# A change to a kernel

A Trainium2 kernel in raw Bass. Each change is traced through the code before it is run; then its result is given, and at the end why.

## The inputs

From the reference program:

~~~python
kernel_name = 'mk_metaformer_d1_conv_nhwc256_r4_9af472'
~~~

The reference program's inputs, by name, type and shape:

~~~text
x: float32 [2, 32, 32, 64]
L0_conv_W_prep: float32 [64, 1280]
L0_conv_b_prep: float32 [1280]
L0_conv_intrinsic: float32 [8, 15, 15, 65]
L0_conv_W_fin: float32 [256, 64]
L0_conv_b_fin: float32 [64]
L0_ffn_Wr: float32 [64, 8]
L0_ffn_br: float32 [8]
L0_ffn_ln_g: float32 [8, 64]
L0_ffn_ln_b: float32 [8, 64]
L0_ffn_W1: float32 [8, 64, 256]
L0_ffn_b1: float32 [8, 256]
L0_ffn_W2: float32 [8, 256, 64]
L0_ffn_b2: float32 [8, 64]
~~~

## The kernel

This version passes the check below. Parts that the changes do not touch are left out, as marked.

~~~python
from contextlib import ExitStack
import concourse.bass as bass
from concourse import mybir
F32 = mybir.dt.float32
F32R = mybir.dt.float32r
I32 = mybir.dt.int32
BF16 = mybir.dt.bfloat16
ALU = mybir.AluOpType
ACT = mybir.ActivationFunctionType
AX = mybir.AxisListType
P = 128
C = 64
NH, HD = 8, 32
WH = 8
WT = WH * WH
NW = 32
NPAIR = NW // 2
NG = NPAIR // 4
TOK = NW * WT
SIDE = 2 * WH - 1
NREL = SIDE * SIDE
NE, HID = 8, 256
EPS_C, EPS_T, EPS_S = 1e-6, 1e-5, 1e-5
QN, Q, K_, KM, V = range(5)
LAG = 16
KINDS = [QN, QN, KM, KM, Q, Q]
def key_tile(c, i):
    g, s = divmod(i - 4, 2)
    return g, 2 * (c - 2) + s
def stage_b():
    order = []
    for c in range(4):
        held = 6 if c == 3 else 8
        for tile, numbers in ((True, range(2)), (False, range(4)), (True, range(2, 6)), (False, range(4, held)),
                              (True, range(6, 8)), (False, range(held, 8))):
            order += [(tile, c, i) for i in numbers]
    return order
def make_plan():
    plan = [(("b1",), 3, 1)] + [(("xt", j), (0, 1, 2, 7)[j], 1) for j in range(NG)]
    def prep(c, n):
        return [(("bd", c, n), 4 + n, 1 if c else 2)]
    for n in (0, 2, 1, 3):
        plan += prep(0, n)
    for tile, c, i in stage_b():
        if tile:
            plan += [(("t", 8 * c + i), i % 4, 2 if c < 2 else 1)]
        elif c == 0:
            plan += prep(1 + i // 4, i % 4)
        elif i < 4:
            plan += prep(c + 2, i)
        elif c == 1:
            plan += [(("xc", i - 4), i, 1)]
        else:
            plan += [(("k",) + key_tile(c, i), i, 1)]
    for step in range(LAG + NG * 4 + 2):
        plan += [(u, b, r) for u, b, r in pe_steps(step)]
    return plan
def pe_steps(t):
    s = []
    if t < NPAIR:
        if t == 0:
            s.append((("v", 0), 6, 1))
        s.append((("score", t), t % 2, 1))
        if t + 1 < NPAIR:
            s.append((("v", t + 1), 6, 1))
    if 1 <= t <= NPAIR:
        s.append((("o", t - 1), 2 + (t - 1) % 2, 1))
    if 2 <= t <= NPAIR + 1 and (t - 2) % 4 == 3:
        s.append((("ss", (t - 2) // 4), 4, 1))
    elif 2 <= t <= NPAIR + 1:
        s.append((("ss part", t - 2), 4, 0))
    def late(lag, *uses):
        j, r = divmod(t - lag, 4)
        return [((use[0], j) + use[1:], bank, 1) for use, bank in uses] if r == 0 and 0 <= j < NG else []
    if t < LAG:
        s += late(6, (("st",), 5)) + late(10, (("on", 0), 7), (("on", 1), 5))
    s += late(15, (("lg",), 6)) + late(11, (("y",), 7))
    u = t - LAG
    if 0 <= u < 4 * NG:
        s += [(("h", 4 * u), (4 * u) % 3, 1), (("h", 4 * u + 1), (4 * u + 1) % 3, 1)]
    if t >= LAG:
        s += late(6, (("st",), 5)) + late(10, (("on", 0), 7))
    s += late(17, (("gt",), 6))
    if 1 <= u <= 4 * NG:
        s.append((("e", u - 1), 3 + (u - 1) % 2, 1))
    if t >= LAG:
        s += late(10, (("on", 1), 5))
    s += late(14, (("x2",), 6))
    if 0 <= u < 4 * NG:
        s += [(("h", 4 * u + 2), (4 * u + 2) % 3, 1), (("h", 4 * u + 3), (4 * u + 3) % 3, 1)]
    if 1 <= u <= 4 * NG:
        s.append((("gb", u - 1), 5, 1))
    if 0 <= u < 4 * NG:
        s.append((("e part", u), 3 + u % 2, 0))
    return s + late(LAG + 5, (("out",), 6))
def metaformer_kernel(nc, x, W_prep, b_prep, rel, rel0, W_fin, b_fin, Wr, br, ln_g, ln_b, W1, b1,
                      W2, b2, out):
    before, at_fill, at_drain = {}, {}, {}
    fills, drains = [0] * 8, [0] * 8
    open_part = {}
    for use, bank, readers in make_plan():
# ... lines 102 to 106 left out
        before[use] = (bank, open_part.pop(bank, drains[bank]))
# ... lines 108 to 110 left out
    with ExitStack() as ctx:
        sem = lambda name: ctx.enter_context(nc.semaphore(name))
        bank_filled = [sem(f"bank{b}_filled") for b in range(8)]
        bank_drained = [sem(f"bank{b}_drained") for b in range(8)]
        PS = [ctx.enter_context(nc.psum_tensor(f"PS{b}", [P, 512], F32)) for b in range(8)]
        def filled(*use):
            return bank_filled[at_fill[use][0]], at_fill[use][1]
        def drained(*use):
            return bank_drained[at_drain[use][0]], at_drain[use][1]
        base = 16640
        arena = ctx.enter_context(nc.sbuf_tensor("arena", [P, (229344 - base - 512) // 4], F32))
        cursor = [base]
        def sb(name, shape, dt=F32, at=None):
            size = 2 if dt == BF16 else 4
            for n in shape[1:]:
                size *= n
            size = -(-size // 32) * 32
            where = at if at is not None else cursor
            t = nc.alloc_sbuf_tensor_at(name, shape, dt, offset=where[0])
            where[0] += size
            return t
        XR = sb("XR", [P, NPAIR, C])
        W2s = sb("W2s", [P, 16, C])
        KT = sb("KT", [P, 2, TOK])
        XC = sb("XC", [P, TOK], F32R)
        WVH = sb("WVH", [P, 256], F32R)
        WVL = sb("WVL", [P, 256], F32R)
        WF = sb("WF", [P, 2, C])
        IDN = sb("IDN", [P, P])
        IDB = sb("IDB", [P, P], BF16)
        ONES2 = sb("ONES2", [P, 32])
        SEL = sb("SEL", [24, 4, P], BF16)
        TRI = sb("TRI", [P, NE, NE], BF16)
        BP = sb("BP", [P, 10])
# ... lines 145 to 147 left out
        LNG = sb("LNG", [P, NE])
        BRB = sb("BRB", [P, NE])
        WRs = sb("WRs", [P, NE])
        WRR = sb("WRR", [P, 2, NE], F32R)
        MV = sb("MV", [P, NPAIR, 2])
        RZ = sb("RZ", [P, 3, NG, 4])
        NHALF = sb("NHALF", [P, 32])
        BNS = sb("BNS", [P, 4, 6])
        tn_at = [cursor[0]]
        TN = sb("TN", [P, NPAIR, 4, 2, WT])
        tm_at = [cursor[0]]
        TM = sb("TM", [P, P, WT])
        bd_at = [[cursor[0]], [cursor[0] + 32768]]
        BD = [sb(f"BD{n}", [P, 2, 4, 1024]) for n in range(2)]
        region = cursor[0]
        XN = sb("XN", [P, NPAIR, 2, C], at=tm_at)
        CEN = sb("CEN", [P, P], at=tm_at)
        LNB = sb("LNB", [C, NE], at=tm_at)
        BFB = sb("BFB", [P, C], at=tm_at)
        RB = sb("RB", [NH, NREL], at=tm_at)
        EB = sb("EB", [NH, WH, SIDE, WH], at=tm_at)
        VE = sb("VE", [P, NPAIR], at=tm_at)
        RS = sb("RS", [P, NPAIR], at=tm_at)
        RA = sb("RA", [P, NPAIR], at=tm_at)
        BNX = sb("BNX", [P, NPAIR, 6], at=tm_at)
        WARM = sb("WARM", [P, 1], at=tm_at)
        NB = sb("NB", [P, NPAIR], at=tm_at)
        WS = sb("WS", [P, 1280], at=tm_at)
        REL = sb("REL", [P, 2, 2, NREL], at=tm_at)
        PN = sb("PN", [P, 2, WH, SIDE, WH], at=tm_at)
        W1E = sb("W1E", [C, NE * HID], at=tn_at)
        r_at = [region]
        WHI = sb("WHI", [P, 1024], F32R, at=r_at)
        WLO = sb("WLO", [P, 1024], F32R, at=r_at)
        XS = sb("XS", [P, NW, WT], F32R, at=r_at)
        ab_at = [r_at[0]]
        PM = sb("PM", [P, 2, WH, SIDE, WH], at=r_at)
        BI = sb("BI", [P, 4, WT], at=r_at)
        stg1 = r_at[0] + 4 * 2048
        STG = [sb(f"STG{n}", [P, 2, 1024], at=r_at) for n in range(2)]
        late = [region]
        OR = sb("OR", [P, 8, 4, 2, HD + 1], at=late)
        ON = sb("ON", [P, 4, 2, 4, HD], at=late)
        ONT = sb("ONT", [P, 4, 2, P], at=late)
        VA = sb("VA", [P, 4, 4, 2], at=late)
        VB = sb("VB", [P, 4, 4, 2], at=late)
        RSC = sb("RSC", [P, 4, 4, 2], at=late)
        PX = sb("PX", [P, 4, NE], at=late)
        M1 = sb("M1", [P, 4], at=late)
        AR = sb("AR", [P, 4, NE], at=late)
        G3 = sb("G3", [P, 4, 3, NE], BF16, at=late)
        ab_at[0] = max(ab_at[0], late[0])
        SR = [sb(f"SR{n}", [P, 512], at=ab_at) for n in range(2)]
        SQ = [sb(f"SQ{n}", [P, 512], at=ab_at) for n in range(2)]
        BV = [sb(f"BV{n}", [P, NH, 2, HD + 1], at=ab_at) for n in range(3)]
        assert ab_at[0] <= stg1, (ab_at, stg1)
        SR.append(sb("SR2", [P, 512], at=ab_at))
        rest = [ab_at[0]]
        SSB = sb("SSB", [P, 512], at=rest)
        LG = sb("LG", [P, 4, NE], at=rest)
        PR = sb("PR", [P, 4, NE], at=rest)
        Z = sb("Z", [P, 4, C], at=rest)
        Z2 = sb("Z2", [P, 4, 2, C], at=rest)
        CG = sb("CG", [P, 4, NE, NE], at=rest)
        CE = sb("CE", [P, 4, NE, NE], BF16, at=rest)
        assert rest[0] <= 229344, rest
        W1H = sb("W1H", [P, NE * HID], F32R, at=bd_at[0])
        W1L = sb("W1L", [P, NE * HID], F32R, at=bd_at[0])
        X2 = sb("X2", [P, TOK], F32R, at=bd_at[0])
        W1R = sb("W1R", [P, 4, HID], at=bd_at[0])
        GT = sb("GT", [24, TOK], BF16, at=bd_at[0])
        HR = [sb(f"HR{n}", [P, 512], at=bd_at[1]) for n in range(4)]
        GB = [sb(f"GB{n}", [P, 512], at=bd_at[1]) for n in range(2)]
        AC = [sb(f"AC{n}", [P, 512], at=bd_at[1]) for n in range(2)]
        GM = sb("GM", [P, 512], at=bd_at[1])
        scratch = nc.dram_tensor("bias_rows", [NH, WH, SIDE * WH], F32).ap()
        x_in = [sem(f"x_in{j}") for j in range(NG)]
        wprep_in = sem("wprep_in")
        w1e_in = sem("w1e_in")
        lnb_in = sem("lnb_in")
        b1_in = sem("b1_in")
        reln_in = sem("reln_in")
        relm_in = sem("relm_in")
        rel0_in = sem("rel0_in")
# ... lines 232 to 237 left out
        pool_step = sem("pool_step")
        consts_ready = sem("consts_ready")
        bd_zeroed = sem("bd_zeroed")
        bv_zeroed = sem("bv_zeroed")
        pm_ready = sem("pm_ready")
        pn_ready = sem("pn_ready")
        bias_rows = sem("bias_rows_ready")
        whi_ready = sem("whi_ready")
        wlo_ready = sem("wlo_ready")
        mv_ready = sem("mv_ready")
        rsc_ready = sem("rsc_ready")
        rz_ready = sem("rz_ready")
        wvh_ready = sem("wvh_ready")
        wvl_ready = sem("wvl_ready")
        xchi_ready = sem("xchi_ready")
        bd_in = [sem(f"bd_in{n}") for n in range(2)]
        half_zeroed = sem("half_zeroed")
        first_spread = sem("first_spread")
        rx_ready = sem("rx_ready")
        xn_ready = sem("xn_ready")
        xn2_ready = sem("xn2_ready")
        xhi_ready = sem("xhi_ready")
        sq_ready = sem("sq_ready")
        on_ready = sem("on_ready")
        wrh_ready = sem("wrh_ready")
        wrr_ready = sem("wrr_ready")
        z2_ready = sem("z2_ready")
        x2hi_ready = sem("x2hi_ready")
        arg_ready = sem("arg_ready")
        tanh_ready = sem("tanh_ready")
        g3_ready = sem("g3_ready")
        w1h_ready = sem("w1h_ready")
        w1l_ready = sem("w1l_ready")
        down_done = sem("down_done")
        gate_done = sem("gate_done")
        sq_used = sem("sq_used")
        xb_ready = sem("xb_ready")
        def moved(c):
            return bd_in[c % 2], 4 * 16 * ((c + 1) // 2)
        block = ctx.enter_context(nc.Block())
        @block.sync
        def _(sp):
            for j in range(NG):
                sp.dma_start(XR[:, 4 * j:4 * j + 4, :], x[:, 4 * j:4 * j + 4, :]).then_inc(x_in[j], 16)
            sp.dma_start(W1E[:, :].rearrange("p (e h) -> p e h", e=NE), W1).then_inc(w1e_in, 16)
            sp.dma_start(REL[:, 0, :, :], rel[:, 0, :, :]).then_inc(reln_in, 16)
            sp.dma_start(WS[0:C, :], W_prep).then_inc(wprep_in, 16)
            sp.dma_start(WS[C:P, :], W_prep).then_inc(wprep_in, 16)
            sp.dma_start(B1[:, :], b1).then_inc(b1_in, 16)
            sp.dma_start(REL[:, 1, :, :], rel[:, 1, :, :]).then_inc(relm_in, 16)
            for dst, src in ((BP[:, :], b_prep),
                             (B2[:, :], b2), (LNG[0:C, :], ln_g), (LNG[C:P, :], ln_g),
                             (BFB[:, :], b_fin.partition_broadcast(P)),
                             (BRB[:, :], br.partition_broadcast(P)), (WRs[0:C, :], Wr), (WRs[C:P, :], Wr),
                             (WF[:, :, :], W_fin), (W2s[:, :, :], W2)):
                sp.dma_start(dst, src).then_inc(small_in, 16)
            for c in range(1, 6):
                for n in range(4):
                    sp.wait_ge(*drained("bd", c, n))
                if c == 1:
                    sp.wait_ge(bd_zeroed, 2)
                else:
                    sp.wait_ge(*filled("t", 8 * (c - 2) + 7))
                for h in range(4):
                    r = slice(HD * h, HD * h + HD)
                    sp.dma_start(BD[c % 2][r, :, h, :], STG[c % 2][r, :, :]).then_inc(bd_in[c % 2], 16)
                if c == 1:
# ... lines 305 to 307 left out
                    for g in range(2):
                        for oy in range(WH):
# ... lines 310 to 312 left out
                            sp.dma_start(BI[r0:r0 + WH, :, :], src).then_inc(bias_in, 16)
            sp.wait_ge(*filled("score", NPAIR // 2 - 1))
            for half in range(2):
                if half:
# ... lines 317 to 323 left out
        N_SMALL = 10
        FIRST = 8
        NDVE = 3
        @block.gpsimd
        def _(pool):
            n = [0]
            def step(ins):
                n[0] += 1
                ins.then_inc(pool_step, 1)
                pool.wait_ge(pool_step, n[0])
# ... lines 334 to 359 left out
            pool.wait_ge(xn2_ready, NG - NDVE)
            nc.gpsimd.tensor_tensor(XR[:, :, :], XR[:, :, :], BFB[:, :].unsqueeze(1).to_broadcast([P, NPAIR, C]),
                                    ALU.add).then_inc(xb_ready, 1)
            pool.wait_ge(xb_ready, 1)
            step(pool.memset(ONES2[:, :], 0.0))
            step(pool.memset(ONES2[0:C, 0:1], 1.0))
            step(pool.memset(ONES2[C:P, 1:2], 1.0))
            step(pool.memset(SEL[:, :, :], 0.0))
            sel = SEL[:, :, :].rearrange("k p (d c) -> k p d c", d=2)
            for part in range(3):
                step(pool.affine_select(out=sel, in_=sel, compare_op=ALU.not_equal, fill=1.0, base=-NE * part,
                                        pattern=[[-2, 4], [-1, 2], [0, C]], channel_multiplier=1))
            step(pool.memset(TRI[:, :, :], 1.0))
# ... lines 373 to 382 left out
            G = nc.gpsimd
            for t in range(NPAIR + 12):
                j, r = divmod(t - 6, 4)
                if r == 0 and 0 <= j < NG:
                    pool.wait_ge(*drained("st", j))
                    vb = VB[:, :, :, :].rearrange("p q h g -> p (q h g)")
# ... lines 389 to 394 left out
                j, r = divmod(t - 12, 4)
                if r == 0 and 0 <= j < NG:
                    pool.wait_ge(mv_ready, j + 1)
                    pool.wait_ge(rsc_ready, min(j + 2, NG))
# ... lines 399 to 409 left out
                    pool.wait_ge(rz_ready, 3 * j + 3)
        @block.tensor
        def _(pe):
            def begin(*use):
                bank, count = before[use]
                if count:
                    pe.wait_ge(bank_drained[bank], count)
                return PS[bank]
            def end(ins, *use):
                ins.then_inc(bank_filled[at_fill[use][0]], 1)
            def shift_bias(experts):
                for e in experts:
                    for c in range(2):
                        m = nc.tensor.matmul(PS[3][:, 2 * e + c:2 * e + c + 1],
                                             W1E[:, e * HID + c * P:e * HID + c * P + P],
                                             LNB[:, e:e + 1], start=True, stop=True)
                return m
            pe.wait_ge(w1e_in, 16)
# ... lines 428 to 430 left out
            for j in range(NG):
                if j < NDVE:
                    pe.wait_ge(xn_ready, j + 1)
                else:
                    pe.wait_ge(xn2_ready, j - NDVE + 1)
                ps = begin("xt", j)
                for n in range(4):
                    m = nc.tensor.transpose(ps[:, n * P:n * P + P],
                                            XN[:, 4 * j + n, :, :].rearrange("p d c -> p (d c)"), IDN[:, :])
                end(m, "xt", j)
            def centred(j):
                if j == 0:
                    pe.wait_ge(consts_ready, 2)
                ps = begin("xc", j)
                for n in range(4):
                    m = nc.tensor.matmul(ps[:, n * P:n * P + P],
                                         XN[:, 4 * j + n, :, :].rearrange("p d c -> p (d c)"), CEN[:, :],
                                         start=True, stop=True)
                end(m, "xc", j)
            def keys(g, s):
                ps = begin("k", g, s)
                end(project(ps, K_, g, XS[:, 8 * s:8 * s + 8, :]), "k", g, s)
            def project(ps, kind, g, moving):
                col = kind * 256 + g * P
                nc.tensor.matmul(ps[:, :], WHI[:, col:col + P], moving, start=True, stop=False)
                return nc.tensor.matmul(ps[:, :], WLO[:, col:col + P], moving, start=False, stop=True)
            pe.wait_ge(whi_ready, 1)
            pe.wait_ge(wlo_ready, 1)
            def prep(c, n):
                g, s = divmod(n, 2)
                half = c % 2
                if KINDS[c] == Q:
                    w0 = 16 * half + 8 * s
                    moving = XS[:, w0:w0 + 8, :]
                else:
                    moving = XS[:, 16 * s:16 * s + 16, 32 * half:32 * half + 32]
                ps = begin("bd", c, n)
                end(project(ps, KINDS[c], g, moving), "bd", c, n)
            def pattern(tile):
                c, i = divmod(tile, 8)
                table = PN if c < 2 else PM
                slot = BD[c % 2]
                if tile == 0:
                    pe.wait_ge(first_spread, 2)
                elif tile == FIRST // 4:
                    for n in range(4):
                        pe.wait_ge(*drained("bd", 0, n))
                elif i == 0:
                    pe.wait_ge(*moved(c))
                ps = begin("t", tile)
                for u in range(4):
                    local = 4 * i + u
                    fy, fx = divmod(32 * (c % 2) + local, WH)
                    for g in range(2):
                        rows = table[:, g, fx, WH - 1 - fy:2 * WH - 1 - fy, :].rearrange("p a b -> p (a b)")
                        moving = slot[:, g, :, 32 * local:32 * local + 32]
                        m = nc.tensor.matmul(ps[g * C:g * C + C, u * P:u * P + P], rows, moving,
                                             start=True, stop=True)
                end(m, "t", tile)
            for n in (0, 2, 1, 3):
                if n < 2:
                    pe.wait_ge(*drained("xt", 2 * n))
                    pe.wait_ge(*drained("xt", 2 * n + 1))
                prep(0, n)
            end(shift_bias(range(5, NE)), "b1")
            pe.wait_ge(pn_ready, 1)
            for tile, c, i in stage_b():
                if tile:
                    if (c, i) == (2, 0):
                        pe.wait_ge(pm_ready, WH)
                    pattern(8 * c + i)
                elif c == 0:
                    prep(1 + i // 4, i % 4)
                elif i < 4:
                    prep(c + 2, i)
                elif c == 1:
                    centred(i - 4)
                else:
                    keys(*key_tile(c, i))
            def values(t):
                ps = begin("v", t)
                nc.tensor.matmul(ps[:, 0:256], XC[:, t * P:t * P + P], WVH[:, :], start=True, stop=False)
                end(nc.tensor.matmul(ps[:, 0:256], XC[:, t * P:t * P + P], WVL[:, :], start=False, stop=True), "v", t)
            def score(t):
                if t == 0:
                    pe.wait_ge(*drained("t", 31))
                    pe.wait_ge(*moved(4))
                if t % 4 == 0:
                    for g in range(2):
                        pe.wait_ge(*drained("k", g, t // 4))
                if t == NPAIR // 2:
                    pe.wait_ge(*moved(5))
                slot = BD[t // (NPAIR // 2)]
                ps = begin("score", t)
                for h in range(4):
                    pair = TM[:, h * NW + 2 * t:h * NW + 2 * t + 2, :].rearrange("p w i -> p (w i)")
                    nc.tensor.matmul(ps[:, h * P:h * P + P], pair, IDN[:, :], start=(h == 0), stop=False,
                                     is_transpose=True, skip_group_check=True)
                for g in range(2):
                    for w in range(2):
                        lo = (2 * t + w) * WT
                        lq = lo % 1024
                        dst = ps[w * C:w * C + C, :].rearrange("p (h g o) -> p h g o", h=4, g=2)[:, :, g, :]
                        m = nc.tensor.matmul(dst, KT[:, g, lo:lo + WT], slot[:, g, :, lq:lq + WT],
                                             start=False, stop=True, skip_group_check=True)
                end(m, "score", t)
            def weighted(t):
                pe.wait_ge(*drained("score", t))
                pe.wait_ge(*drained("v", t))
                ps = begin("o", t)
                for h in range(4):
                    for g in range(2):
                        dst = ps[g * C:g * C + C, h * 66:h * 66 + 66]
                        m = nc.tensor.matmul(dst, SR[t % 3][:, (2 * h + g) * C:(2 * h + g) * C + C],
                                             BV[t % 3][:, 4 * g + h, :, :].rearrange("p w d -> p (w d)"),
                                             start=True, stop=True)
                end(m, "o", t)
            def squares(t):
                q = t % 4
                pe.wait_ge(sq_ready, t + 1)
                last = q == 3
                ps = begin("ss", t // 4) if last else begin("ss part", t)
                m = nc.tensor.matmul(ps[32 * q:32 * q + 32, :], ONES2[:, :], SQ[t % 2][:, :], start=True, stop=True)
                m.then_inc(bank_filled[4] if last else sq_used, 1)
            def hidden(n):
                u, r = divmod(n, 4)
                j, ep = divmod(u, 4)
                c, d = divmod(r, 2)
                col = (2 * ep + d) * HID + c * P
                ps = begin("h", n)
                nc.tensor.matmul(ps[:, :], W1H[:, col:col + P], X2[:, j * 512:j * 512 + 512], start=True, stop=False)
                end(nc.tensor.matmul(ps[:, :], W1L[:, col:col + P], X2[:, j * 512:j * 512 + 512],
                                     start=False, stop=True), "h", n)
            def down(u, c):
                ep = u % 4
                pe.wait_ge(*drained("h", 4 * u + 2 * c))
                pe.wait_ge(*drained("h", 4 * u + 2 * c + 1))
                ps = begin("e part", u) if c == 0 else PS[before[("e", u)][0]]
                for d in range(2):
                    m = nc.tensor.matmul(ps[d * C:d * C + C, :], W2s[:, 2 * (2 * ep + d) + c, :],
                                         HR[(2 * c + d) % 4][:, :], start=(c == 0), stop=(c == 1),
                                         skip_group_check=True)
                m.then_inc(down_done if c == 0 else bank_filled[before[("e", u)][0]], 1)
            for t in range(LAG + 4 * NG + 2):
                for use, _, _ in pe_steps(t):
                    kind, a = use[0], use[1]
                    if kind == "v":
                        if a == 0:
                            pe.wait_ge(wvh_ready, 1)
                            pe.wait_ge(wvl_ready, 1)
                            pe.wait_ge(*drained("xc", NG - 1))
                        values(a)
                    elif kind == "score":
                        score(a)
                    elif kind == "o":
                        if a < 3:
                            pe.wait_ge(bv_zeroed, a + 1)
                        weighted(a)
                    elif kind == "ss part":
                        if a == 0:
                            pe.wait_ge(consts_ready, 3)
                        squares(a)
                    elif kind == "ss":
                        squares(4 * a + 3)
                    elif kind == "st":
                        pe.wait_ge(*drained("ss", a))
                        ps = begin("st", a)
                        for h in range(4):
                            m = nc.tensor.transpose(ps[:, h * P:h * P + P], SSB[:, h * P:h * P + P], IDN[:, :])
                        end(m, "st", a)
                    elif kind == "on":
                        half = use[2]
                        pe.wait_ge(on_ready, 4 * a + 2 * half + 2)
                        ps = begin("on", a, half)
                        for q in range(2):
                            for w in range(2):
                                m = nc.tensor.transpose(ps[:, (2 * q + w) * P:(2 * q + w) * P + P],
                                                        ON[:, 2 * half + q, w, :, :].rearrange("p h d -> p (h d)"),
                                                        IDN[:, :])
                        end(m, "on", a, half)
                    elif kind == "y":
                        if a == 0:
                            pe.wait_ge(small_in, 16 * N_SMALL)
                        pe.wait_ge(*drained("on", a, 1))
                        ps = begin("y", a)
                        for q in range(4):
                            for g in range(2):
                                m = nc.tensor.matmul(ps[:, q * C:q * C + C], ONT[:, q, g, :], WF[:, g, :],
                                                     start=(g == 0), stop=(g == 1))
                        end(m, "y", a)
                    elif kind == "lg":
                        if a == 0:
                            pe.wait_ge(wrr_ready, 1)
                        pe.wait_ge(*drained("x2", a))
                        ps = begin("lg", a)
                        for q in range(4):
                            lo = (4 * a + q) * P
                            m = nc.tensor.matmul(ps[:, 2 * q * NE:2 * (q + 1) * NE], X2[:, lo:lo + P],
                                                 WRR[:, :, :].rearrange("p k e -> p (k e)"), start=True, stop=True)
                        end(m, "lg", a)
                    elif kind == "x2":
                        pe.wait_ge(z2_ready, a + 1)
                        ps = begin("x2", a)
                        for q in range(4):
                            m = nc.tensor.transpose(ps[:, q * P:q * P + P],
                                                    Z2[:, q, :, :].rearrange("p d c -> p (d c)"), IDN[:, :])
                        end(m, "x2", a)
                    elif kind == "gt":
                        pe.wait_ge(g3_ready, a + 1)
                        ps = begin("gt", a)
                        half_words = ps[0:24, 0:256].bitcast(BF16)
                        for q in range(4):
                            m = nc.tensor.transpose(half_words[:, q * P:q * P + P],
                                                    G3[:, q, :, :].rearrange("p k e -> p (k e)"), IDB[:, :])
                        end(m, "gt", a)
                    elif kind == "gb":
                        if a % 4 == 0:
                            pe.wait_ge(*drained("gt", a // 4))
                        ps = begin("gb", a)
                        end(nc.tensor.matmul(ps[:, :], SEL[:, a % 4, :], GT[:, (a // 4) * 512:(a // 4) * 512 + 512],
                                             start=True, stop=True), "gb", a)
                    elif kind == "h":
                        if a == 0:
                            pe.wait_ge(w1h_ready, NE)
# ... lines 655 to 657 left out
                        hidden(a)
                    elif kind == "e part":
                        down(a, 0)
                    elif kind == "e":
                        down(a, 1)
                    elif kind == "out":
                        last = a == NG - 1
                        pe.wait_ge(gate_done, 3 * a + (2 if last else 3))
                        ps = begin("out", a)
                        for src in [AC[a % 2], GM] if last else [AC[a % 2]]:
                            if src is GM:
                                pe.wait_ge(*drained("e", 4 * NG - 1))
                            for q in range(4):
                                m = nc.tensor.matmul(ps[:, q * P:q * P + P], src[:, q * P:q * P + P], IDN[:, :],
                                                     start=(q == 0 and src is not GM),
                                                     stop=(q == 3 and (not last or src is GM)),
                                                     is_transpose=True, skip_group_check=True)
                        end(m, "out", a)
        def weight_steps(t):
            return {9: (0, 1), 10: (2, 3), 13: (4, 5), 14: (6, 7)}.get(t, ())
        def twice(x):
            return x.unsqueeze(1).to_broadcast([P, 2, C])
        def token_order(c, dst):
            return dst if KINDS[c] == Q else dst.rearrange("p (o w) -> p w o", w=NW)
        def spread_first(engine, add, heads):
            engine.wait_ge(bd_zeroed, 1)
            engine.wait_ge(half_zeroed, 1)
            for part in range(2):
                tokens = slice(FIRST, 32) if part else slice(0, FIRST)
                for n in range(4) if part else (0, 2, 1, 3):
                    g, s = divmod(n, 2)
                    if part == 0:
                        engine.wait_ge(*filled("bd", 0, n))
                    for h in heads:
                        r = slice(HD * h, HD * h + HD)
                        dst = token_order(0, BD[0][r, g, h, :])[:, 16 * s:16 * s + 16, tokens]
                        last = add(dst, PS[4 + n][r, :].rearrange("p (w o) -> p w o", w=16)[:, :, tokens],
                                   BP[r, 2 * KINDS[0] + g:2 * KINDS[0] + g + 1])
                    if part:
                        last.then_inc(bank_drained[4 + n], 1)
                    elif n == 3:
                        last.then_inc(first_spread, 1)
        def stage(engine, add, c, n):
            g, s = divmod(n, 2)
            if c >= 3:
                engine.wait_ge(*moved(c - 2))
            engine.wait_ge(*filled("bd", c, n))
            bias = BP[:, 2 * KINDS[c] + g:2 * KINDS[c] + g + 1]
            if KINDS[c] == Q:
                last = add(STG[c % 2][:, g, 512 * s:512 * s + 512], PS[4 + n][:, :], bias)
            else:
                last = add(token_order(c, STG[c % 2][:, g, :])[:, 16 * s:16 * s + 16, :],
                           PS[4 + n][:, :].rearrange("p (w o) -> p w o", w=16), bias)
            last.then_inc(bank_drained[4 + n], 1)
        def move_tn(engine, copy, tile, g):
            o0 = 4 * tile
            engine.wait_ge(*filled("t", tile))
            for w in range(2):
                src = PS[tile % 4][g * C:g * C + C, :].rearrange("p (o h t w) -> p w o h t", o=4, h=4, w=2)[:, w]
                last = copy(TN[w * C:w * C + C, :, :, g, o0:o0 + 4].rearrange("p t h o -> p o h t"), src)
            last.then_inc(bank_drained[tile % 4], 1)
        @block.scalar
        def _(act):
            A = nc.scalar.activation
            def act_spread(dst, src, bias):
                return A(dst, src, ACT.Identity, bias=bias)
# ... lines 724 to 746 left out
            for tile, c, i in stage_b():
# ... lines 748 to 759 left out
                if c == 1:
                    j = i - 4
                    act.wait_ge(*filled("xc", j))
                    A(XC[:, 512 * j:512 * j + 512], PS[b][:, :], ACT.Copy).then_inc(xchi_ready, 1)
                elif c >= 2:
                    g, s = key_tile(c, i)
                    act.wait_ge(*filled("k", g, s))
                    A(KT[:, g, 512 * s:512 * s + 512], PS[b][:, :], ACT.Identity,
                      bias=BP[:, 2 * K_ + g:2 * K_ + g + 1]).then_inc(bank_drained[b], 1)
            def hidden_act(n):
# ... lines 770 to 774 left out
                if n >= 4:
                    u0, c0 = divmod(n // 2 - 2, 2)
                    if c0:
                        act.wait_ge(*filled("e", u0))
                    else:
                        act.wait_ge(down_done, u0 + 1)
                b = n % 3
                A(HR[n % 4][:, :], PS[b][:, :], ACT.Gelu, bias=B1P[:, col:col + 1]).then_inc(bank_drained[b], 1)
            def high_half(t):
                j, r = divmod(t - 14, 4)
                if r == 0 and 0 <= j < NG:
                    act.wait_ge(*filled("x2", j))
                    A(X2[:, 512 * j:512 * j + 512], PS[6][:, :], ACT.Copy).then_inc(x2hi_ready, 1)
            def output_transposed(t):
                j, r = divmod(t - 10, 4)
                if r == 0 and 0 <= j < NG:
                    for half in range(2):
                        act.wait_ge(*filled("on", j, half))
                        if half == 0 and j >= 1:
                            act.wait_ge(*filled("y", j - 1))
                        for q in range(2):
                            src = PS[7 - 2 * half][:, 2 * q * P:2 * q * P + 2 * P]\
                                .rearrange("p (w g o) -> p g w o", w=2, g=2)
                            last = A(ONT[:, 2 * half + q, :, :].rearrange("p g (w o) -> p g w o", w=2), src, ACT.Copy)
                        last.then_inc(bank_drained[7 - 2 * half], 1)
            def spread_weights(t):
                j, r = divmod(t - 17, 4)
                if r == 0 and 0 <= j < NG:
                    act.wait_ge(*filled("gt", j))
                    A(GT[:, 512 * j:512 * j + 512], PS[6][0:24, 0:256].bitcast(BF16),
                      ACT.Copy).then_inc(bank_drained[6], 1)
            def router_tanh(t):
                j, r = divmod(t - 16, 4)
                if r == 0 and 0 <= j < NG:
                    act.wait_ge(arg_ready, j + 1)
                    A(PX[:, :, :], AR[:, :, :], ACT.Tanh).then_inc(tanh_ready, 1)
            for t in range(LAG + 4 * NG + 1):
                if t < NPAIR:
                    for tv in ([0, 1] if t == 0 else [t + 1]):
                        if tv >= NPAIR:
                            continue
                        if tv < 3:
                            act.wait_ge(bv_zeroed, tv + 1)
                        else:
                            act.wait_ge(*filled("o", tv - 3))
                        act.wait_ge(*filled("v", tv))
                        for w in range(2):
                            last = A(BV[tv % 3][w * C:w * C + C, :, w, 0:HD],
                                     PS[6][w * C:w * C + C, 0:256].rearrange("p (h d) -> p h d", h=NH), ACT.Copy)
                        last.then_inc(bank_drained[6], 1)
                        if t == 0 and tv == 0:
                            continue
                    act.wait_ge(*drained("score", t))
                    if t >= 2 and (t - 2) % 4 == 3:
                        act.wait_ge(*filled("ss", (t - 2) // 4))
                    elif t >= 2:
                        act.wait_ge(sq_used, t - 1 - (t - 1) // 4)
                    A(SQ[t % 2][:, :], SR[t % 3][:, :], ACT.Square).then_inc(sq_ready, 1)
                if 1 <= t <= NPAIR:
                    a = t - 1
                    if a == 0:
                        act.wait_ge(*filled("k", 1, NG - 1))
                    if a >= 8:
                        act.wait_ge(on_ready, a - 7)
                    act.wait_ge(*filled("o", a))
                    A(OR[:, a % 8, :, :, :].rearrange("p h w d -> p (h w d)"), PS[2 + a % 2][:, 0:264],
                      ACT.Copy).then_inc(bank_drained[2 + a % 2], 1)
                if 5 <= t and (t - 5) % 4 == 0 and (t - 5) // 4 < NG:
                    j = (t - 5) // 4
                    if j >= 1:
                        act.wait_ge(*filled("st", j - 1))
                    else:
                        act.wait_ge(*moved(5))
                    act.wait_ge(*filled("ss", j))
                    A(SSB[:, :], PS[4][:, :], ACT.Copy).then_inc(bank_drained[4], 1)
                if t < LAG:
                    output_transposed(t)
                if t < LAG:
                    high_half(t)
                for e in weight_steps(t):
                    if e % 4 == 0:
                        act.wait_ge(w1r_in, 32 * (e // 4 + 1))
                    A(W1H[:, e * HID:e * HID + HID], W1R[:, e % 4, :], ACT.Copy,
                      scale=LNG[:, e:e + 1]).then_inc(w1h_ready, 1)
                u = t - LAG
                if 0 <= u < 4 * NG:
                    if u == 0:
                        act.wait_ge(*filled("score", NPAIR - 1))
                        act.wait_ge(*drained("b1"))
                for n in range(4 * u, 4 * u + 4):
# ... lines 865 to 878 left out
        def _(dve):
            n = [0]
            def step(ins):
                n[0] += 1
                ins.then_inc(dve_step, 1)
                dve.wait_ge(dve_step, n[0])
            V_ = nc.vector
            def inverse_root(y, v, work):
                step(V_.tensor_scalar(y.bitcast(I32), v.bitcast(I32), -0.5, float(0x5F3759DF), ALU.mult, ALU.add))
                for _ in range(3):
                    step(V_.scalar_tensor_tensor(out=work, in0=y, scalar=-0.5, in1=y, op0=ALU.mult, op1=ALU.mult))
                    step(V_.tensor_tensor(work, work, v, ALU.mult))
                    step(V_.scalar_tensor_tensor(out=y, in0=work, scalar=1.5, in1=y, op0=ALU.add, op1=ALU.mult))
            def moments(xin, j):
                for q in range(4):
                    last = V_.bn_stats(BNS[:, q, :], xin[:, q, :])
                step(last)
                for q in range(4):
                    last = V_.bn_aggr(MV[:, 4 * j + q, :], BNS[:, q, :])
                return last
            def normalise(dst, xin, root, j):
                for q in range(4):
                    last = V_.tensor_scalar(dst(q), xin(q), MV[:, 4 * j + q, 0:1], root(q), ALU.subtract, ALU.mult)
                return last
# ... lines 903 to 907 left out
            step(last)
            for q in range(NPAIR):
                last = V_.bn_aggr(MV[:, q, :], BNX[:, q, :])
            step(last)
# ... lines 912 to 923 left out
            def dve_spread(dst, src, bias):
                return V_.tensor_scalar(dst, src, bias, None, ALU.add)
# ... lines 926 to 934 left out
            for is_tile, c, i in stage_b():
                tile = 8 * c + i
                if not is_tile:
                    if tile in (1, 3):
                        stage(dve, dve_spread, 1, tile)
                    if tile == 4:
# ... lines 941 to 944 left out
                        last.then_inc(bias_rows, 1)
                    if c == 1 and i >= 4:
                        j = i - 4
                        b = i
# ... lines 949 to 953 left out
                if c < 2:
                    move_tn(dve, V_.tensor_copy, tile, 1)
                else:
                    i0 = 4 * (tile - 16)
                    if tile == 16:
# ... lines 959 to 969 left out
            def score_variance(t):
                j, r = divmod(t - 6, 4)
                if r == 0 and 0 <= j < NG:
                    q0 = (4 * j) % 8
                    dve.wait_ge(*drained("o", 4 * j + 3))
# ... lines 975 to 979 left out
                    dve.wait_ge(*filled("st", j))
                    ss = PS[5][:, :].rearrange("p (h q r) -> p q h r", h=4, q=4)[:, :, :, 0:2]
                    V_.tensor_tensor(VB[:, :, :, :], ss, VA[:, :, :, :], ALU.add).then_inc(bank_drained[5], 1)
            for t in range(LAG + 4 * NG + 3):
                u = t - LAG - 2
                if 0 <= u < 4 * NG:
                    j, ep = divmod(u, 4)
                    if ep == 0 and j >= 2:
                        dve.wait_ge(*filled("out", j - 2))
                    dve.wait_ge(*drained("gb", u))
# ... lines 990 to 992 left out
                    b = 3 + u % 2
                    dst = AC[j % 2] if ep == 0 else GM
                    ins = V_.scalar_tensor_tensor(out=dst[:, :], in0=PS[b][:, :], scalar=B2[:, ep:ep + 1],
                                                  in1=GB[u % 2][:, :], op0=ALU.add, op1=ALU.mult)
# ... lines 997 to 1007 left out
                if t < NPAIR:
# ... lines 1009 to 1013 left out
                    if t >= 3:
                        dve.wait_ge(*filled("o", t - 3))
                        dve.wait_ge(sq_ready, t - 2)
                    dve.wait_ge(*filled("score", t))
                    dst = SR[t % 3][:, :]
# ... lines 1019 to 1106 left out
def kernel(**inputs):
# ... lines 1108 to 1131 left out
    args = [nc.dram_tensor(f"in_{k}", v.shape, mybir.dt.from_np(v.dtype), kind="ExternalInput").ap()
            for k, v in arrays.items()]
    out = nc.dram_tensor("out", (P, NPAIR, C), F32, kind="ExternalOutput").ap()
# ... lines 1135 to 1139 left out
~~~

## The check

Each version is built for the chip and then run in the instruction-level simulator with its race detector on. The run must end, and the outputs must be finite and agree with the reference within bounds. A version can fail by a data race, a semaphore race, a deadlock, NaN or inf, wrong values, a read of memory that it has not written, or a refusal by the build. The simulator fills memory that was never written with NaN and refuses most reads of bytes that still belong to an earlier tile. The race detector takes semaphore waits and drains, with what follows from them, as order. Queue order serves between TensorE's matmuls and transposes, except in the row-tile case below; on another engine it does not order a compute instruction's write after an earlier compute instruction's read, whatever the distance. It also counts as data races, when nothing orders them, two engines on one PSUM bank and 32-partition quadrant, reads included; two matmuls from different row tiles of one tiling mode into one bank and quadrant; and two Pool instructions in which different Q7 cores both read or both write the same 16 partitions, the cores being counted from each operand's start partition. A wait on an engine's compute instruction covers its earlier compute instructions. Most reads of SBUF or PSUM bytes last written under another tensor's name are refused, padding included.

## Change 1, to the kernel above

~~~diff
--- before.py
+++ after.py
@@ -67,8 +67,6 @@
         s.append((("o", t - 1), 2 + (t - 1) % 2, 1))
     if 2 <= t <= NPAIR + 1 and (t - 2) % 4 == 3:
         s.append((("ss", (t - 2) // 4), 4, 1))
-    elif 2 <= t <= NPAIR + 1:
-        s.append((("ss part", t - 2), 4, 0))
     def late(lag, *uses):
         j, r = divmod(t - lag, 4)
         return [((use[0], j) + use[1:], bank, 1) for use, bank in uses] if r == 0 and 0 <= j < NG else []
@@ -175,7 +173,8 @@
         WS = sb("WS", [P, 1280], at=tm_at)
         REL = sb("REL", [P, 2, 2, NREL], at=tm_at)
         PN = sb("PN", [P, 2, WH, SIDE, WH], at=tm_at)
-        W1E = sb("W1E", [C, NE * HID], at=tn_at)
+        W1E = sb("W1E", [C, NE * HID], at=[tn_at[0]])
+        SQ = sb("SQ", [P, NPAIR, 512], at=[tn_at[0]])
         r_at = [region]
         WHI = sb("WHI", [P, 1024], F32R, at=r_at)
         WLO = sb("WLO", [P, 1024], F32R, at=r_at)
@@ -198,7 +197,7 @@
         G3 = sb("G3", [P, 4, 3, NE], BF16, at=late)
         ab_at[0] = max(ab_at[0], late[0])
         SR = [sb(f"SR{n}", [P, 512], at=ab_at) for n in range(2)]
-        SQ = [sb(f"SQ{n}", [P, 512], at=ab_at) for n in range(2)]
+        ab_at[0] += 4096
         BV = [sb(f"BV{n}", [P, NH, 2, HD + 1], at=ab_at) for n in range(3)]
         assert ab_at[0] <= stg1, (ab_at, stg1)
         SR.append(sb("SR2", [P, 512], at=ab_at))
@@ -270,7 +269,6 @@
         w1l_ready = sem("w1l_ready")
         down_done = sem("down_done")
         gate_done = sem("gate_done")
-        sq_used = sem("sq_used")
         xb_ready = sem("xb_ready")
         def moved(c):
             return bd_in[c % 2], 4 * 16 * ((c + 1) // 2)
@@ -545,13 +543,13 @@
                                              BV[t % 3][:, 4 * g + h, :, :].rearrange("p w d -> p (w d)"),
                                              start=True, stop=True)
                 end(m, "o", t)
-            def squares(t):
-                q = t % 4
-                pe.wait_ge(sq_ready, t + 1)
-                last = q == 3
-                ps = begin("ss", t // 4) if last else begin("ss part", t)
-                m = nc.tensor.matmul(ps[32 * q:32 * q + 32, :], ONES2[:, :], SQ[t % 2][:, :], start=True, stop=True)
-                m.then_inc(bank_filled[4] if last else sq_used, 1)
+            def squares(j):
+                pe.wait_ge(sq_ready, 4 * j + 4)
+                ps = begin("ss", j)
+                for q in range(4):
+                    m = nc.tensor.matmul(ps[32 * q:32 * q + 32, :], ONES2[:, :], SQ[:, 4 * j + q, :],
+                                         start=True, stop=True)
+                end(m, "ss", j)
             def hidden(n):
                 u, r = divmod(n, 4)
                 j, ep = divmod(u, 4)
@@ -586,12 +584,10 @@
                         if a < 3:
                             pe.wait_ge(bv_zeroed, a + 1)
                         weighted(a)
-                    elif kind == "ss part":
+                    elif kind == "ss":
                         if a == 0:
                             pe.wait_ge(consts_ready, 3)
                         squares(a)
-                    elif kind == "ss":
-                        squares(4 * a + 3)
                     elif kind == "st":
                         pe.wait_ge(*drained("ss", a))
                         ps = begin("st", a)
@@ -825,11 +821,7 @@
                         if t == 0 and tv == 0:
                             continue
                     act.wait_ge(*drained("score", t))
-                    if t >= 2 and (t - 2) % 4 == 3:
-                        act.wait_ge(*filled("ss", (t - 2) // 4))
-                    elif t >= 2:
-                        act.wait_ge(sq_used, t - 1 - (t - 1) // 4)
-                    A(SQ[t % 2][:, :], SR[t % 3][:, :], ACT.Square).then_inc(sq_ready, 1)
+                    A(SQ[:, t, :], SR[t % 3][:, :], ACT.Square).then_inc(sq_ready, 1)
                 if 1 <= t <= NPAIR:
                     a = t - 1
                     if a == 0:
~~~

### Trace

1. The diff, hunk by hunk.
 - `pe_steps`: the "ss part" uses (bank 4, 0 readers) go; "ss" stays at t = 5, 9, 13, 17.
 - Arena: `W1E` is placed by a fresh list at the same `tn_at[0]`; new `SQ` [P, 16, 512] fp32 at `tn_at[0]`, over `TN`.
 - Arena: the two old `SQ` buffers go, replaced by `ab_at[0] += 4096`.
 - Semaphore `sq_used` goes.
 - `squares(j)`: one wait on `sq_ready`, four matmuls into quadrants 0 to 3 of bank 4, one `end`.
 - PE dispatch: "ss part" goes; the `consts_ready` 3 wait moves to the first "ss".
 - ACT: the waits on `filled("ss", ..)` and `sq_used` before the Square go; the output becomes `SQ[:, t, :]`.

2. Placement. `tn_at = [cursor[0]]` is taken before `TN` is allocated, so `tn_at[0]` is TN's first byte. TN holds 16·4·2·64·4 = 32768 bytes per partition; SQ holds 16·512·4 = 32768. SQ covers TN exactly and does not reach `TM`. W1E takes 8192 bytes at the same start as before. Since each new list is private, SQ starts at TN's start and not after W1E. SQ[:, t] is bytes 2048t to 2048t+2047, the bytes of TN[:, t].

3. Do the other tensors move? The old SQ0 and SQ1 took 2·512·4 = 4096 bytes in `ab_at`; the added 4096 equals that. `BV`, the assertion against `stg1`, `SR2` and `rest` keep their offsets. No growth elsewhere.

4. Is TN still live when SQ is written over it? TN is filled by `move_tn` for tiles 0 to 15, by ACT (visible through the same helper) and by DVE with g = 1, in the layout pair, h, g, o. That is the column order of a score bank, `"p (h g o)"` with h=4, g=2, so TN[:, t] fits the addend of score t. The DVE instruction that forms `SR[t % 3]` after `filled("score", t)` lies on left-out lines, and its operands are not printed. Every printed fact agrees with a read of TN[:, t] there, followed by the score drain.
 Square t runs after `act.wait_ge(*drained("score", t))`. With t = 0, SQ slot 0 is written after score 0's drain and slots 1 to 15 of TN stay untouched; with t = 7, slots 8 to 15 stay whole; with t = 15, nothing remains. A read of TN[:, t+1] by a later score meets bytes that only Square t+1 will replace. The wait on the drain orders the read before the write across engines.

5. Are the older writes of those bytes ordered before SQ's? W1E is read by `shift_bias`, finished with "b1"; TN already overwrote it. TN's writes increment bank drains, PE passes `drained("t", 31)` before score 0, DVE drains score 0, and only then does ACT write SQ. DVE's own TN writes precede its drains in an engine that a wait covers. That order is a semaphore chain and not queue position.

6. Is SQ ever read under a wrong name or unwritten? `squares(0)` waits `sq_ready` ≥ 4 and reads SQ slots 0 to 3. Each Square increments once, in order t = 0..15, so 4 means slots 0 to 3 written. j = 1 waits 8 for slots 4 to 7; j = 3 waits 16 for slots 12 to 15. Each slot is written whole, 128 partitions by 512, under the name SQ. The later TN reads touch higher slots still named TN, so neither name meets the other's bytes provided the TN read is per pair.

7. Does bank 4's accounting hold without the parts? Parts had 0 readers and incremented `sq_used`, never `bank_filled[4]`; "ss" still fills once and is drained once by the SSB copy. `before[use]` takes `open_part.pop(bank, drains[bank])`; with no open part the default is the drains so far. For ss 0 that covers the last key or projection use of bank 4; for ss 1 it includes ss 0's drain. The handling of 0-reader uses is partly left out, but "e part" still uses it. "e part" 1 on bank 4 at step 17 comes after ss 3 in the list and so waits for the SSB copy of ss 3.

8. Are the four matmuls legal together? Each has `ONES2` [128, 32] stationary and SQ [128, 512] moving, 512 fp32 columns, one bank. The outputs start at partitions 0, 32, 64, 96, separate column tiles, all with the same full row span, so no two row tiles meet. `start=True` clears only its own quadrant, as the Trainium skill's PSUM page gives the zero region as bank by written quadrants. All four read fp32, as before. `end` sits on the last one, and matmuls complete in program order by the Trainium skill's TensorE page.

9. Did the removed ACT waits protect anything else? Old SQ reuse no longer exists: 16 slots, one write each. The lost wait also told ACT that PE had reached squares t-2. Still there: `drained("score", t)` implies PE's steps through t-1. BV waits `filled("o", tv - 3)`, OR waits `filled("o", a)` and `on_ready`, SSB waits `filled("st", j - 1)` and `filled("ss", j)`, ONT waits `filled("y", j - 1)`. W1H at t = 9 overlays BD[0], last read by score 7, and drained score 9 covers it. HR overlays BD[1] and waits `filled("score", 15)`. DVE's SR reuse waits both `filled("o", t - 3)` and `sq_ready` t-2. Those waits name their own uses, and none leans on `sq_used`.

10. Can a cycle form? At PE step 5, ss 0 needs Square 3. ACT reaches Square 3 with score 3 drained, and its work at t = 4 and 5 needs o 3, o 4 and score 5, all issued before ss 0 in step 5. ACT's SSB copy at t = 5 then waits for ss 0. At step 17, ss 3 needs 16 squares, the last made at ACT t = 15; ACT at t = 16 needs o 15 of PE step 16, already issued. "st" 0 at step 6 waits the ss 0 drain. The removals only loosen ACT and the moved constants wait only comes later; ONES2 has no earlier reader.

11. Weighing. No printed step fails. The riskiest new access is the Square writing `SQ[:, t, :]` over TN[:, t]; `act.wait_ge(*drained("score", t))` closes it, given that the unseen DVE line reads TN per pair, which the layouts support. The forecast is a pass.

Verdict before the run: it passes the check (chance of passing: 88 in 100).

### Result

The version passed the check. It also gave the right result on a Trainium2 chip.

## Why change 1 passed

A near version failed with a data race:

~~~text
RaceCondition: Single-core race (core 0)
WRITE(BV1_114) without proper synchronization with prior op READ(BI_98) which is DVE instruction #139, but this WRITE is only synchronized with DVE instructions through #138.
Prior Instruction I-2712 : DVE TensorTensor wait:S[bank0_filled]>=9 out=[dt.float32@TM_74_set+48:[[8192, 128], [1, 4], [64, 128]]] in=[dt.float32@PS0_set:[[512, 128], [1, 512]], dt.float32@BI_98_set+48:[[256, 128], [1, 4], [64, 4], [0, 32]]] op=AluOpType.add  update:S[bank0_drained]++1
Current Instruction I-316 :  PL Memset wait:S[bv_zeroed]>=1 out=[dt.float32@BV1_114_set:[[528, 128], [1, 528]]] mode=Const constant=0  update:S[pool_step]++1
~~~

From that version to this one:

~~~diff
--- before.py
+++ after.py
@@ -198,4 +198,5 @@
         ab_at[0] = max(ab_at[0], late[0])
         SR = [sb(f"SR{n}", [P, 512], at=ab_at) for n in range(2)]
+        ab_at[0] += 4096
         BV = [sb(f"BV{n}", [P, NH, 2, HD + 1], at=ab_at) for n in range(3)]
         assert ab_at[0] <= stg1, (ab_at, stg1)
~~~

Replacing the two old `SQ` buffers frees 2·512·4 = 4096 bytes in `ab_at`, and everything allocated after them would slide down. The line `ab_at[0] += 4096` keeps it in place.

Offsets from `region`: `PM` follows `WHI`, `WLO` and `XS` at 16384 and takes 7680, so `BI` occupies 24064 to 25088. The `late` buffers end at 17504 and two `SR` buffers bring `ab_at` to 21600. With the added 4096, `BV[0]` starts at 25696, above `BI`; the three `BV` buffers of 2112 bytes end at 32032, below `stg1` at 33280.

The near version lacks that line, so `BV[1]` covers 23712 to 25824, including all of `BI`. The message names exactly this: Pool's Memset I-316 writes BV1 while the earlier DVE TensorTensor I-2712 reads `BI`, and the write is synchronized with DVE only through #138, one short of #139. In the passing version the three buffers lie inside `STG[0]` (25088 to 33280) instead. Pool's waits before the memsets are on left-out lines; the two runs show that they suffice there and do not cover this read of `BI`.

The deciding rule, from the check and the message: a write needs a semaphore path after another engine's earlier read of the same bytes. The other new overlay, `SQ` on `TN`, is ordered by `act.wait_ge(*drained("score", t))`.

The trace in hindsight. Step 3 decided it: the 4096 added equals the 4096 removed, so `BV`, `SR2` and `rest` keep their offsets. It did not say what lies beneath a lower `BV`, namely `PM` and `BI` besides `STG[0]`. Step 4 rested on the left-out DVE line that reads `TN`, and step 7 on the partly left-out handling of uses with 0 readers. The pass settles both doubts for the simulator, and the right result on the chip agrees with them.

To carry over. When a buffer is removed from a stacked arena whose regions overlay others, recount the offsets of everything after it and check which live tensors the moved buffers would then cover.
